# A change to a kernel

A Trainium2 kernel in raw Bass. Each change is traced through the code before it is run; then its result is given, and at the end why.

## The kernel

This version passes the check below. Parts that the changes do not touch are left out, as marked.

~~~python
from contextlib import ExitStack
import concourse.bass as bass
from concourse import mybir
F32 = mybir.dt.float32
F32R = mybir.dt.float32r
F16 = mybir.dt.float16
I32 = mybir.dt.int32
U16 = mybir.dt.uint16
ALU = mybir.AluOpType
ACT = mybir.ActivationFunctionType
AX = mybir.AxisListType
EPS = 1e-5
X_SCALE = 256.0
BIAS16 = 1024 + 32
def flamingo_block(nc, x, ctx_in, g_xattn, g_ffn, qweight, wscale, wzero, wbias, out):
    B, R, D = x.shape
    K = ctx_in.shape[1]
    N, WP = qweight.shape
    P = 128
    CH = D // P
    GW = K // 2
    assert K % 2 == 0 and GW <= 512 and R <= P
    ROWS = [P, P, GW - 2 * P] * 2
    FIRST = [0, P, 2 * P, GW, GW + P, GW + 2 * P]
    NT = len(ROWS)
    NCH = D // 512
    G4 = D // 4
    LAST = B - 1
    RING = 5
    HALVED = 5
    PAIRS = 3
    ORDER = [0, 1, 2, 5, 3, 4]
    LAST_ORDER = [3, 0, 5, 1, 4, 2]
    AHEAD = 3
    MW = GW + GW % 2
    NB = N // 512
    MT = -(-B * R // P)
    MROWS = [min(P, B * R - m * P) for m in range(MT)]
    RT = 4
    EARLY = (LAST * R) // P
    TAIL = MROWS[-1]
    STRIPS = P // 32
    assert TAIL <= 32 and CH % STRIPS == 0 and EARLY == MT - 2
    with ExitStack() as stack:
        def sb(name, shape, dt=F32):
            return stack.enter_context(nc.sbuf_tensor(name, shape, dt))
        def psum(name, shape):
            return stack.enter_context(nc.psum_tensor(name, shape, F32))
        def sem(name):
            return stack.enter_context(nc.semaphore(name))
        x1_dram = nc.dram_tensor("x1_scratch", (B, R, D), F32, kind="Internal").ap()
        rows_dram = nc.dram_tensor("rows_scratch", (B * R, D + 1), F32, kind="Internal").ap()
# ... lines 53 to 56 left out
        with ExitStack() as attention:
            qT = attention.enter_context(nc.sbuf_tensor("qT", [P, 2, CH, R], F32R))
            khi, klo = (attention.enter_context(nc.sbuf_tensor(name, [P, RING, MW], F32R)) for name in ("khi", "klo"))
        consts = sb("consts", [P, 3, D])
        sb("consts_rest", [P, 736])
        assert 3 * D + 736 >= 2 * CH * R + 2 * RING * MW + 32
        xa = sb("xa", [P, D + 8])
        xres = [sb(f"xres{k}", [P, D + 8]) for k in range(2)]
        E = sb("E", [P, 2, GW])
        ph = sb("ph", [P, 2, HALVED, R], F32R)
        pT = sb("pT", [P, R])
        ident = sb("ident", [P, P])
        ident16 = sb("ident16", [P, P], F16)
        fold = sb("fold", [P, 32])
        fold_r = sb("fold_r", [P, 32], F32R)
        stats = sb("stats", [P, 2, NCH, 6])
        mr = sb("mr", [P, 2, 2])
        ln = sb("ln", [P, 2, 4])
# ... lines 75 to 81 left out
        with ExitStack() as attention:
            vhi, vlo = (attention.enter_context(nc.sbuf_tensor(name, [P, PAIRS, D], F32R)) for name in ("vhi", "vlo"))
        with ExitStack() as ahead:
            parts_hi, parts_lo = (ahead.enter_context(nc.sbuf_tensor(name, [P, 512], F32R)) for name in ("parts_hi", "parts_lo"))
        late = sb("late", [P, 2 * PAIRS, D])
        def region(par, t, n=1, more=0):
            return raw[:, par, t:t + n, :].rearrange("p t d -> p (t d)")[:, 0:n * D + more]
        wraw = [region(0, 2 * k)[:, 0:WP].bitcast(I32) for k in range(2)]
        unp = [region(0, 1)[:, k * 1024:(k + 1) * 1024].bitcast(U16).rearrange("p (j g) -> p j g", j=4) for k in range(2)]
        WT = [region(0, 4, 2).bitcast(F16).rearrange("p (c n) -> p c n", c=CH),
              region(1, 3, 2).bitcast(F16).rearrange("p (c n) -> p c n", c=CH)]
        wn = [xa[:, k * 1024:(k + 1) * 1024].bitcast(F16) for k in range(2)]
        scB, bB, cB = (consts[:, k, :] for k in range(3))
        xrow = [xa[:, 0:D + 1], region(1, 2, 1, 1),
                late[:, 1:3, :].rearrange("p t d -> p (t d)")[:, D - 8:2 * D - 7]]
        XROW = [(0, 0), (0, 1), (1, 0), (0, 2), (2, 0), (1, 1), (0, 3)]
# ... lines 98 to 101 left out
        S = psum("S", [P, 2, 512])
        S0 = psum("S0", [P, 2, 512])
        pv = [psum(f"pv{n}", [P, 512]) for n in range(2)] + [S0[:, n, :] for n in range(2)]
        T = [psum(f"T{k}", [P, 512]) for k in range(2)] + pv[0:2]
        ACC = [S[:, 0, :], S[:, 1, :]] + [b[:, :] for b in pv[0:2]] + pv[2:]
        NA = len(ACC)
        s_raw = [[sem(f"s_raw{p}{t}") for t in range(NT)] for p in range(2)]
        PIECES = [[(0, 1), (1, 1), (2, 2)], [(0, 2), (2, 2)]]
        s_first = [[[sem(f"s_first{b}{g}{c}") for c in range(NCH)] for g in range(2)] for b in range(2)]
        s_xa0 = [sem(f"s_xa0{c}") for c in range(NCH)]
        s_xa = sem("s_xa")
        s_xres = [sem(f"s_xres{k}") for k in range(2)]
# ... lines 114 to 136 left out
        s_pvt = sem("s_pvt")
        s_pv = sem("s_pv")
        s_x1 = sem("s_x1")
        s_stat = [sem(f"s_stat{k}") for k in range(2)]
        s_aggr = [sem(f"s_aggr{k}") for k in range(2)]
# ... lines 142 to 149 left out
        s_vlo = sem("s_vlo")
# ... lines 151 to 153 left out
        s_hi = sem("s_hi")
        s_u1 = sem("s_u1")
        s_u = sem("s_u")
        s_tg = sem("s_tg")
        s_k = sem("s_k")
        s_consts = sem("s_consts")
        s_fold = sem("s_fold")
        s_strips = sem("s_strips")
        s_parts_hi, s_parts = sem("s_parts_hi"), sem("s_parts")
        s_fold_r = sem("s_fold_r")
        s_wn = sem("s_wn")
        s_wt = [sem(f"s_wt{k}") for k in range(RT)]
        s_y = sem("s_y")
        s_acc = sem("s_acc")
        s_e1 = sem("s_e1")
        s_e2 = sem("s_e2")
        s_mul = sem("s_mul")
        s_o = sem("s_o")
        s_last = sem("s_last")
        FILL = {}
        fills = [0] * len(T)
        def fill(kind, i, n, first=0):
            for f in range(first, first + n):
                k = f % 4 if kind == "S" or kind == "q" and i < 2 else f % 2
                FILL[kind, i, f] = k, fills[k]
                fills[k] += 1
        fill("q", 0, 4)
        fill("S", 0, 2 * CH)
        fill("q", 1, 4)
        for i in range(B):
            if i < LAST:
                fill("S", i + 1, 2 * CH)
                fill("P", i, 2)
            if i + 2 < B:
                fill("q", i + 2, 4)
            elif i < LAST:
                fill("x", 0, 2)
                fill("P", LAST, 2)
                fill("x", 0, 2, 2)
        for n in range(2):
            fill("W", n, 2)
        fill("x", 1, 4)
        for n in range(2, RT):
            fill("W", n, 2)
        fill("x", 2, 4)
        for m, n in ((3, RT), (4, RT + 1)):
            fill("x", m, 2)
            fill("W", n, 2)
            fill("x", m, 2, 2)
        fill("W", RT + 2, 2)
        fill("x", 5, 4)
        fill("x", 6, 1)
        fill("W", RT + 3, 2)
        def bank(kind, i, f):
            return FILL[kind, i, f]
        def w_tiles_after(nb, m):
            if m == 4 and nb + 2 < NB:
                return [(nb + 2) * RT]
            if m < RT - 1 and 1 <= nb < NB - 1:
                return [(nb + 1) * RT + m + 1]
            return []
        def tile(j):
            nb, p = divmod(j, MT)
            return nb, p if nb < NB - 1 or p < MT - 2 else 2 * MT - 3 - p
        def batches_for(m):
            return -(-min(B * R, (m + 1) * P) // R)
        def halved(b):
            return HALVED if b < LAST else PAIRS
        def lo_made(eng, b, t):
            eng.wait_ge(s_vlo, b * HALVED + t + 1)
        def x1_stored(eng, n):
            for k in range(2):
                eng.wait_ge(s_x1out[k], 16 * len(range(k, n, 2)))
        block = stack.enter_context(nc.Block())
        @block.sync
        def _(sp):
            def load_ctx(b, t):
                sp.dma_start(raw[0:ROWS[t], b % 2, t, 0:D], ctx_in[b, FIRST[t]:FIRST[t] + ROWS[t], :]).then_inc(s_raw[b % 2][t], 16)
            def used(b, t):
                if t < halved(b):
                    lo_made(sp, b, t)
                    if b == 0:
                        sp.wait_ge(s_scores, 1)
                else:
                    sp.wait_ge(s_pvt, b + 1)
            def next_x(b):
                k, u = bank("q", b - 1, 3)
                sp.wait_ge(s_turned[k], u + 1)
                sp.dma_start(xa[0:R, 0:D], x[b]).then_inc(s_xa, 16)
            def next_xres(i):
                if i >= 2:
                    sp.wait_ge(s_rowsout, 16 * (i - 1))
                sp.dma_start(xres[i % 2][0:R, 0:D], x[i]).then_inc(s_xres[i % 2], 16)
            def x1_out(i):
                sp.wait_ge(s_x1, i * NCH + NCH)
                sp.dma_start(x1_dram[i], xres[i % 2][0:R, 0:D]).then_inc(s_x1out[i % 2], 16)
            def rows_out(i):
                sp.wait_ge(s_rows, i + 1)
                src = xres[i % 2 if i < LAST else 1 - i % 2]
                sp.dma_start(rows_dram[i * R:(i + 1) * R, :], src[0:R, 0:D + 1]).then_inc(s_rowsout, 16)
            def piece(c):
                return slice(c * 512, (c + 1) * 512)
            for c in range(NCH):
                sp.dma_start(xa[0:R, piece(c)], x[0, :, piece(c)]).then_inc(s_xa0[c], 16)
            def context_pieces(b):
                for g in range(2):
                    for c, n in PIECES[g]:
                        if (b, g, c) == (0, 1, 2):
                            next_x(1)
                        cols = slice(c * 512, (c + n) * 512)
                        for t in range(3 * g, 3 * g + 3):
                            sp.dma_start(raw[0:ROWS[t], b, t, cols],
                                         ctx_in[b, FIRST[t]:FIRST[t] + ROWS[t], cols]).then_inc(s_first[b][g][c], 16)
            context_pieces(0)
            for k, g in enumerate((g_xattn, g_ffn)):
                sp.dma_start(gates[:, k:k + 1], g.partition_broadcast(P)).then_inc(s_gate, 16)
            context_pieces(1)
            for i in range(2):
                next_xres(i)
            for b in range(2, B):
                if b >= 3:
                    next_x(b)
                    x1_out(b - 3)
                if b >= 4:
                    rows_out(b - 4)
                for t in range(3):
                    used(b - 2, t)
                    load_ctx(b, t)
                if b >= 4:
                    next_xres(b - 2)
                for t in (3, 5, 4):
                    used(b - 2, t)
                    load_ctx(b, t)
            def load_w(n):
                if n >= 2:
                    sp.wait_ge(s_u, n - 1)
                sp.dma_start(wraw[n % 2], qweight[n * P:(n + 1) * P, :]).then_inc(s_w[n % 2], 16)
            def load_rows(m):
                if m == 0:
                    k, u = bank("q", LAST, 3)
                    sp.wait_ge(s_turned[k], u + 1)
                elif m == 4:
                    sp.wait_ge(s_pv, B * NCH)
                elif XROW[m][1]:
                    k, u = bank("x", XROW.index((XROW[m][0], XROW[m][1] - 1)), 3)
                    sp.wait_ge(s_turned[k], u + 1)
                if XROW[m][1]:
                    sp.wait_ge(s_rs, XROW.index((XROW[m][0], XROW[m][1] - 1)) + 1)
                sp.wait_ge(s_rowsout, 16 * batches_for(m))
                k, u = XROW[m]
                sp.dma_start(xrow[k][0:MROWS[m], :], rows_dram[m * P:m * P + MROWS[m], :]).then_inc(s_xrow[k], 16)
            def load_x1(j):
                nb, m = tile(j)
                r = MROWS[m]
                if j == 0:
                    x1_stored(sp, LAST)
                if nb == 0 and m == EARLY:
                    x1_stored(sp, B)
                if j >= 4:
                    sp.wait_ge(s_o, j - 3)
                sp.dma_start(x1t[j % 4][0:r, :], x1_rows[m * P:m * P + r, nb * 512:(nb + 1) * 512]).then_inc(s_x1t[j % 4], 16)
            load_rows(0)
            x1_out(LAST - 2)
            used(LAST - 1, 0)
            load_w(0)
            used(LAST - 1, 2)
            load_w(1)
            rows_out(LAST - 3)
            next_xres(LAST - 1)
            load_w(2)
            load_w(3)
            sp.wait_ge(s_scores, B)
            sp.dma_start(scB, wscale.rearrange("n o -> (n o)").partition_broadcast(P)).then_inc(s_scB, 16)
            sp.dma_start(bB, wbias.partition_broadcast(P)).then_inc(s_bB, 16)
            sp.dma_start(cB, wzero.rearrange("n o -> (n o)").partition_broadcast(P)).then_inc(s_cB, 16)
            load_rows(1)
            rows_out(LAST - 2)
            x1_out(LAST - 1)
            next_xres(LAST)
            used(LAST, 2)
            load_rows(2)
            load_w(RT)
            load_rows(3)
            load_w(RT + 1)
            rows_out(LAST - 1)
            load_rows(4)
            x1_out(LAST)
            for j in range(2):
                load_x1(j)
            load_w(RT + 2)
            rows_out(LAST)
            for j in range(2, 4):
                load_x1(j)
            load_w(RT + 3)
            load_rows(5)
            load_rows(6)
            for j in range(NB * MT - 1):
                    nb, m = tile(j)
                    r = MROWS[m]
                    sp.wait_ge(s_o, j + 1)
                    sp.dma_start(out_rows[m * P:m * P + r, nb * 512:(nb + 1) * 512], ot[j % 4][0:r, :]).then_inc(s_out[j % 4], 16)
                    if j + 4 < NB * MT:
                        load_x1(j + 4)
                    if nb == 0 and m in (1, 3):
                        load_w(2 * RT + m // 2)
                    for n in w_tiles_after(nb, m):
# ... lines 360 to 371 left out
        def _(pool):
# ... lines 373 to 379 left out
            pool.memset(fold[:, :], 0.0).then_inc(s_fold, 1)
            for k in range(STRIPS):
                pool.wait_ge(s_fold, k + 1)
                pool.affine_select(out=fold[:, :], in_=fold[:, :], compare_op=ALU.not_equal, fill=1.0,
# ... lines 384 to 408 left out
            def context_lo(b, t):
                r = ROWS[t]
                pool.wait_ge(s_vhi, b * HALVED + t + 1)
                k = (b * HALVED + t) % PAIRS
                pool.tensor_tensor(vlo[0:r, k, :], raw[0:r, b % 2, t, 0:D], vhi[0:r, k, :].bitcast(F32),
                                   ALU.subtract).then_inc(s_vlo, 1)
            def row_sums(m):
                k, u = XROW[m]
                pool.wait_ge(s_xrow[k], 16 * u + 16)
                pool.tensor_scalar(rs_all[0:MROWS[m], m:m + 1], xrow[k][0:MROWS[m], D:D + 1], -1.0, None, ALU.mult).then_inc(s_rs, 1)
            rstd(0, 0)
            rstd(0, 1)
            pool.wait_ge(s_q, NCH + 1)
            for t in range(PAIRS):
                context_lo(0, t)
            for i in range(B):
# ... lines 425 to 428 left out
                for t in range(PAIRS, halved(i)):
                    context_lo(i, t)
                if i >= 1 and i != LAST - 1:
                    rstd(1, i - 1)
                if i == LAST - 1:
# ... lines 434 to 442 left out
        @block.scalar
        def _(act):
            def copied(kind, i, f, dst, src, **how):
                k, u = bank(kind, i, f)
                act.wait_ge(s_turned[k], u + 1)
                act.activation(dst, src(T[k]), ACT.Copy, **how).then_inc(s_free[k], 1)
            def queries(b, fills=range(4)):
                for f in fills:
                    k, u = bank("q", b, f)
                    act.wait_ge(s_turned[k], u + 1)
                    act.activation(qT[:, 0, 4 * f:4 * f + 4, :], T[k][:, 0:4 * R].rearrange("p (c r) -> p c r", r=R),
                                   ACT.Copy).then_inc(s_qhi, 1)
            def keys_hi(b, between):
                for f in range(2 * CH):
                    if f in between:
                        between[f]()
                    k, u = bank("S", b, f)
                    act.wait_ge(s_turned[k], u + 1)
                    act.activation(khi[:, (b * 2 * CH + f) % RING, 0:GW], T[k][:, 0:GW], ACT.Copy).then_inc(s_khi, 1)
            def context_hi(b, t):
                n = b * HALVED + t
                if n >= PAIRS:
                    was, tile = divmod(n - PAIRS, HALVED)
                    if tile == ORDER[-1]:
                        act.wait_ge(s_pv, was * NCH + NCH)
                    else:
                        act.wait_ge(s_vused, was * (HALVED - 1) + tile + 1)
                act.activation(vhi[0:ROWS[t], n % PAIRS, :], raw[0:ROWS[t], b % 2, t, 0:D], ACT.Copy).then_inc(s_vhi, 1)
            def ln1_norm(b):
                act.wait_ge(s_rstd[0], b + 1)
                act.activation(xa[0:R, 0:D], xa[0:R, 0:D], ACT.Identity, bias=shift[0:R, 0:1], scale=mr[0:R, 0, 1:2]).then_inc(s_q, 1)
            def ln2_norm(b):
                act.wait_ge(s_rstd[1], b + 1)
                if b < LAST:
                    act.wait_ge(s_x1out[b % 2], 16 * (b // 2) + 16)
                else:
                    act.wait_ge(s_rowsout, 16 * LAST)
                dst = xres[b % 2 if b < LAST else 1 - b % 2]
                act.activation(dst[0:R, 0:D], xres[b % 2][0:R, 0:D], ACT.Identity, bias=shift[0:R, 1:2], scale=mr[0:R, 1, 1:2],
                               accum_out=dst[0:R, D:D + 1]).then_inc(s_rows, 1)
            def exps(b):
                if b >= 1:
                    k, u = bank("P", b - 1, 1)
                    act.wait_ge(s_turned[k], u + 1)
                act.wait_ge(s_nmax, b + 1)
                act.activation(E[0:R, :, :], (S if b else S0)[0:R, :, 0:GW], ACT.Exp, bias=soft[0:R, b % 2, 0:1],
                               scale=scale[0:R, b:b + 1] if b < 2 else 1.0, accum_out=soft[0:R, b % 2, 1:2]).then_inc(s_exp, 1)
            def probs(b):
                k, u = bank("P", b, 0)
                act.wait_ge(s_turned[k], u + 1)
                act.activation(ph[:, 0, 0:2, :], T[k][:, 0:2 * R].rearrange("p (t r) -> p t r", r=R), ACT.Copy)
                act.activation(ph[0:ROWS[2], 0, 2, :], T[k][0:ROWS[2], 2 * R:3 * R], ACT.Copy).then_inc(s_phi, 1)
                k, u = bank("P", b, 1)
                act.wait_ge(s_turned[k], u + 1)
                if 1 <= b < LAST:
                    act.wait_ge(s_pv, b * NCH)
                src = T[k][:, 0:2 * R].rearrange("p (t r) -> p t r", r=R)
                if b < LAST:
                    act.activation(pT[0:ROWS[5], :], T[k][0:ROWS[5], 2 * R:3 * R], ACT.Copy)
                    act.activation(ph[:, 0, 3:5, :], src, ACT.Copy).then_inc(s_phi, 1)
                else:
                    act.activation(E[:, :, 0:R], src, ACT.Copy).then_inc(s_phi, 1)
            def rows_hi(m, half):
                if m == 5:
                    x1_stored(act, B)
                r = MROWS[m]
                for f in (2 * half, 2 * half + 1):
                    k, u = bank("x", m, f)
                    act.wait_ge(s_turned[k], u + 1)
                    act.activation(xT[m][:, 0, 4 * f:4 * f + 4, :], T[k][:, :].rearrange("p (c r) -> p c r", r=r),
                                   ACT.Copy).then_inc(s_hi, 1)
            def tail_hi():
                k, u = bank("x", MT - 1, 0)
                act.wait_ge(s_turned[k], u + 1)
                act.activation(xT[MT - 1][:, 0, :, :], T[k][:, :].rearrange("p (c r) -> p c r", r=TAIL), ACT.Copy).then_inc(s_hi, 1)
            def weights(n):
                nb, rt = divmod(n, RT)
                for f in range(2):
                    copied("W", n, f, WT[nb % 2][:, 8 * f:8 * f + 8, rt * P:(rt + 1) * P],
                           lambda t: t[:, :].bitcast(F16).rearrange("p (c n) -> p c n", n=P), bias=-float(BIAS16))
            def weights_exact(n):
                if n >= 2 * RT + 2:
                    act.wait_ge(s_wt[(n - 2) % RT], 16 * ((n - 2) // RT - 1))
                act.wait_ge(s_u, n + 1)
                act.activation(wn[n % 2], unp[n % 2].rearrange("p j g -> p (j g)").bitcast(F16), ACT.Copy,
                               bias=-float(BIAS16)).then_inc(s_wn, 1)
            def weights_turned(n):
                nb, rt = divmod(n, RT)
                act.wait_ge(s_y, (nb - 1) * MT)
                act.wait_ge(s_wn, n - 2 * RT + 1)
                act.dma_start_transpose(WT[nb % 2][:, :, rt * P:(rt + 1) * P], wn[n % 2]).then_inc(s_wt[rt], 16)
            def strips(nb):
                if nb == 0:
                    act.wait_ge(s_fold, 1 + STRIPS)
                    act.activation(fold_r[:, :], fold[:, :], ACT.Copy).then_inc(s_fold_r, 1)
                else:
                    act.wait_ge(s_y, nb * MT)
                act.wait_ge(s_strips, nb + 1)
                j = nb * MT + MT - 1 - (nb == NB - 1)
                act.activation(parts_hi[:, :], ACC[j % NA][:, :], ACT.Copy).then_inc(s_parts_hi, 1)
            queries(0)
            keys_hi(0, {17: lambda: context_hi(0, 0), 24: lambda: context_hi(0, 1)})
            queries(1)
            act.dma_start(xa[0:R, 0:D], x[2]).then_inc(s_xa, 16)
            def first_exps():
                exps(0)
                act.wait_ge(s_gate, 32)
                act.activation(tg[:, 0:2], gates[:, :], ACT.Tanh).then_inc(s_tanh, 1)
            for i in range(LAST):
                between = {}
                if i == 0:
                    between[7] = first_exps
                    between[13] = lambda: context_hi(0, 2)
                if i >= 1:
                    between[6] = lambda: context_hi(i, 2)
                if i >= 2:
                    between[12] = lambda: ln2_norm(i - 2)
                keys_hi(i + 1, between)
                probs(i)
                exps(i + 1)
                if i + 2 < B:
                    ln1_norm(i + 2)
                context_hi(i, 3)
                context_hi(i, 4)
                context_hi(i + 1, 0)
                if i + 2 < B:
                    queries(i + 2)
                else:
                    lo_made(act, i, 3)
                    rows_hi(0, 0)
                    probs(LAST)
                    ln2_norm(i - 1)
                    rows_hi(0, 1)
                context_hi(i + 1, 1)
            context_hi(LAST, 2)
            weights(0)
            weights(1)
            rows_hi(1, 0)
            rows_hi(1, 1)
            weights(2)
            ln2_norm(LAST - 1)
            weights(3)
            for h in range(2):
                rows_hi(2, h)
            ln2_norm(LAST)
            rows_hi(3, 0)
            weights(RT)
            rows_hi(3, 1)
            rows_hi(4, 0)
            weights(RT + 1)
            rows_hi(4, 1)
            weights(RT + 2)
            for h in range(2):
                rows_hi(5, h)
            tail_hi()
            strips(0)
            weights(RT + 3)
            weights_exact(2 * RT)
            for nb in range(1, NB):
                if nb + 1 < NB:
                    weights_turned((nb + 1) * RT)
                for m in range(MT):
                    if m == MT - 2:
                        strips(nb)
                    for n in w_tiles_after(nb, m):
                        weights_exact(n)
                        if n % RT:
                            weights_turned(n)
        @block.vector
        def _(dve):
            def stats_piece(k, b, src, c):
                dve.bn_stats(stats[0:R, k, c, :], src[0:R, c * 512:(c + 1) * 512]).then_inc(s_stat[k], 1)
            def mean_and_variance(k, b):
                dve.wait_ge(s_stat[k], b * NCH + NCH)
                if k == 0 and b in (1, 2):
                    dve.wait_ge(s_rstd[0], b)
                if b >= 1:
                    dve.wait_ge(s_rows if k else s_q, b if k else NCH + b - 1)
                dve.bn_aggr(mr[0:R, k, :], stats[0:R, k, :, :].rearrange("p a b -> p (a b)")).then_inc(s_aggr[k], 1)
            def ln1_stats(b, c):
                if b == 0:
                    dve.wait_ge(s_xa0[c], 16)
                elif c == 0:
                    dve.wait_ge(s_xa, 16 * b)
                stats_piece(0, b, xa, c)
                if c == NCH - 1:
                    mean_and_variance(0, b)
            def centred(b):
                dve.wait_ge(s_aggr[0], b + 1)
                for p in [xa[0:R, c * 512:(c + 1) * 512] for c in range(NCH)] if b == 0 else [xa[0:R, 0:D]]:
                    dve.tensor_scalar(p, p, mr[0:R, 0, 0:1], None, ALU.subtract).then_inc(s_q, 1)
            def row_max(b):
                dve.wait_ge(s_scores, b + 1)
                nmax = soft[0:R, b % 2, 0:1]
                scores = S if b else S0
                if b >= 2:
                    dve.tensor_reduce(nmax, scores[0:R, :, 0:GW], AX.XY, ALU.max, negate=True).then_inc(s_nmax, 1)
                else:
                    dve.tensor_reduce(nmax, scores[0:R, :, 0:GW], AX.XY, ALU.max, negate=True).then_inc(s_max, 1)
                    dve.wait_ge(s_max, b + 1)
                    dve.wait_ge(s_rstd[0], b + 1)
                    dve.tensor_scalar(nmax, nmax, scale[0:R, b:b + 1], None, ALU.mult).then_inc(s_nmax, 1)
            def coef(b):
                dve.wait_ge(s_exp, b + 1)
                dve.reciprocal(soft[0:R, b % 2, 2:3], soft[0:R, b % 2, 1:2]).then_inc(s_rcp, 1)
                if b == 0:
                    dve.wait_ge(s_tanh, 1)
                dve.wait_ge(s_rcp, b + 1)
                dve.tensor_scalar(soft[0:R, b % 2, 3:4], soft[0:R, b % 2, 2:3], tg[0:R, 0:1], None, ALU.mult).then_inc(s_coef, 1)
            def residual(i):
                dve.wait_ge(s_xres[i % 2], 16 * (i // 2) + 16)
                dve.wait_ge(s_coef, i + 1)
                for n in range(NCH):
                    dve.wait_ge(s_pv, i * NCH + n + 1)
                    piece = xres[i % 2][0:R, n * 512:(n + 1) * 512]
                    dve.scalar_tensor_tensor(out=piece, in0=pv[n][0:R, :], scalar=soft[0:R, i % 2, 3:4], in1=piece,
                                             op0=ALU.mult, op1=ALU.add).then_inc(s_x1, 1)
            def ln2_stats(i):
                dve.wait_ge(s_x1, i * NCH + NCH)
                for c in range(NCH):
                    stats_piece(1, i, xres[i % 2], c)
                mean_and_variance(1, i)
            def probs_lo(b):
                k, u = bank("P", b, 0)
                dve.wait_ge(s_phi, 2 * b + 1)
                dve.tensor_tensor(ph[:, 1, 0:2, :], T[k][:, 0:2 * R].rearrange("p (t r) -> p t r", r=R),
                                  ph[:, 0, 0:2, :].bitcast(F32), ALU.subtract)
                dve.tensor_tensor(ph[0:ROWS[2], 1, 2, :], T[k][0:ROWS[2], 2 * R:3 * R], ph[0:ROWS[2], 0, 2, :].bitcast(F32),
                                  ALU.subtract).then_inc(s_free[k], 1)
                k, u = bank("P", b, 1)
                dve.wait_ge(s_phi, 2 * b + 2)
                if b == LAST:
                    dve.tensor_copy(pT[0:ROWS[5], :], T[k][0:ROWS[5], 2 * R:3 * R]).then_inc(s_free[k], 1)
                    return
                dve.tensor_tensor(ph[:, 1, 3:5, :], T[k][:, 0:2 * R].rearrange("p (t r) -> p t r", r=R),
                                  ph[:, 0, 3:5, :].bitcast(F32), ALU.subtract).then_inc(s_free[k], 1)
            def rows_lo(m, half):
                r = MROWS[m]
                for f in (2 * half, 2 * half + 1):
                    k, u = bank("x", m, f)
                    dve.wait_ge(s_hi, 4 * m + f + 1)
                    hi, lo = (xT[m][:, h, 4 * f:4 * f + 4, :] for h in range(2))
                    dve.tensor_tensor(lo, T[k][:, :].rearrange("p (c r) -> p c r", r=r), hi, ALU.subtract).then_inc(s_free[k], 1)
            def tail_lo():
                k, u = bank("x", MT - 1, 0)
                dve.wait_ge(s_hi, 4 * (MT - 1) + 1)
                hi, lo = (xT[MT - 1][:, h, :, :] for h in range(2))
                dve.tensor_tensor(lo, T[k][:, :].rearrange("p (c r) -> p c r", r=TAIL), hi, ALU.subtract).then_inc(s_free[k], 1)
# ... lines 691 to 710 left out
            def unpack(n):
                for k in range(5):
                    unpack_piece(n, k)
            def scale_and_bias():
                dve.wait_ge(s_scB, 16)
                dve.tensor_scalar(scB, scB, tg[:, 2:3], None, ALU.mult).then_inc(s_k, 1)
                dve.wait_ge(s_bB, 16)
                dve.tensor_scalar(bB, bB, tg[:, 1:2], None, ALU.mult).then_inc(s_consts, 1)
            def shares():
                dve.wait_ge(s_cB, 16)
                dve.wait_ge(s_k, 1)
                dve.scalar_tensor_tensor(out=cB, in0=cB, scalar=32.0, in1=scB, op0=ALU.subtract, op1=ALU.mult).then_inc(s_consts, 1)
            def before(j):
                nb, m = tile(j)
                r, cols, t = MROWS[m], slice(nb * 512, (nb + 1) * 512), x1t[j % 4]
                if j == 0:
                    dve.wait_ge(s_consts, 2)
                if nb == 0:
                    dve.wait_ge(s_rs, m + 1)
                dve.wait_ge(s_x1t[j % 4], 16 * (j // 4) + 16)
                dve.scalar_tensor_tensor(out=t[0:r, :], in0=cB[0:r, cols], scalar=rs_all[0:r, m:m + 1], in1=t[0:r, :],
                                         op0=ALU.mult, op1=ALU.add).then_inc(s_e1, 1)
                dve.wait_ge(s_e1, j + 1)
                dve.tensor_tensor(t[0:r, :], t[0:r, :], bB[0:r, cols], ALU.add).then_inc(s_e2, 1)
            def after(j):
# ... lines 736 to 741 left out
                for h in range(halves):
                    part, cols = slice(h * w, (h + 1) * w), slice(nb * 512 + h * w, nb * 512 + (h + 1) * w)
                    dve.wait_ge(s_y, j + 1 + h)
                    dve.tensor_tensor(o[0:r, part], ACC[(j + h) % NA][0:r, part], scB[0:r, cols], ALU.mult).then_inc(s_mul, 1)
# ... lines 746 to 748 left out
            def strips_lo(nb):
                j = nb * MT + MT - 1 - (nb == NB - 1)
                dve.wait_ge(s_parts_hi, nb + 1)
                dve.tensor_tensor(parts_lo[:, :], ACC[j % NA][:, :], parts_hi[:, :].bitcast(F32), ALU.subtract).then_inc(s_parts, 1)
            def queries_lo(b, fills=range(4)):
                for f in fills:
                    k, u = bank("q", b, f)
                    dve.wait_ge(s_qhi, 4 * b + f + 1)
                    dve.tensor_tensor(qT[:, 1, 4 * f:4 * f + 4, :], T[k][:, 0:4 * R].rearrange("p (c r) -> p c r", r=R),
                                      qT[:, 0, 4 * f:4 * f + 4, :].bitcast(F32), ALU.subtract).then_inc(s_free[k], 1)
            def keys_lo(b, between):
                for f in range(2 * CH):
                    if f in between:
                        between[f]()
                    k, u = bank("S", b, f)
                    slot = (b * 2 * CH + f) % RING
                    dve.wait_ge(s_khi, b * 2 * CH + f + 1)
                    dve.tensor_tensor(klo[:, slot, 0:GW], T[k][:, 0:GW], khi[:, slot, 0:GW].bitcast(F32),
                                      ALU.subtract).then_inc(s_free[k], 1)
            dve.memset(khi[:, :, GW:MW].bitcast(F32), 0.0).then_inc(s_pad, 1)
            dve.memset(klo[:, :, GW:MW].bitcast(F32), 0.0).then_inc(s_pad, 1)
            def pieces_of(b, first, step):
                return {first + step * c: lambda c=c: ln1_stats(b, c) for c in range(NCH)}
            def first_coef():
                coef(0)
                dve.tensor_scalar(tg[:, 2:3], tg[:, 1:2], 1.0 / X_SCALE, None, ALU.mult).then_inc(s_tg, 1)
                dve.wait_ge(s_tg, 1)
            for c in range(NCH):
                ln1_stats(0, c)
            centred(0)
# ... lines 779 to 825 left out
            before(1)
            after(1)
            unpack(RT + 3)
            before(2)
            after(2)
            before(3)
            rows_lo(5, 0)
            rows_lo(5, 1)
            tail_lo()
            for j in range(3, MT):
                if j == MT - 2:
                    strips_lo(0)
                for n in w_tiles_after(0, j):
                    unpack(n)
                before(j + 1)
                after(j)
            for nb in range(1, NB):
                for m in range(MT):
                    j = nb * MT + m
                    if m == MT - 2 - (nb == NB - 1):
                        strips_lo(nb)
                    for n in w_tiles_after(nb, m):
                        unpack(n)
                    if j + 1 < NB * MT:
                        before(j + 1)
                    after(j)
        @block.tensor
        def _(pe):
            def turn(kind, i, f, blocks):
                k, u = bank(kind, i, f)
                if u >= 1:
                    pe.wait_ge(s_free[k], u)
                for dst, src, n in blocks:
                    last = pe.transpose(dst(T[k]), src, ident[0:n, 0:n])
                last.then_inc(s_turned[k], 1)
            def written(kind, i, f):
                k, u = bank(kind, i, f)
                pe.wait_ge(s_free[k], u + 1)
            def at(j, width, r=P):
                return lambda t: t[0:r, j * width:(j + 1) * width]
            def queries(b, fills=range(4)):
                for f in fills:
                    if b == 0:
                        pe.wait_ge(s_q, f + 1)
                    elif f == 0:
                        pe.wait_ge(s_q, b + NCH)
                    turn("q", b, f, [(at(j, R), xa[0:R, (4 * f + j) * P:(4 * f + j + 1) * P], R) for j in range(4)])
            def scores(b, between={}):
                into = S if b else S0
                for f in range(2 * CH + AHEAD):
                    if f in between:
                        between[f]()
                    if f < 2 * CH:
                        g, c = divmod(f, CH)
                        if b < 2 and c % 4 == 0 and any(c == 4 * begin for begin, n in PIECES[g]):
                            pe.wait_ge(s_first[b][g][c // 4], 48)
                        elif b >= 2 and c == 0:
                            for t in range(3):
                                pe.wait_ge(s_raw[b % 2][3 * g + t], 16 * (b // 2))
                        if b >= 2 and f in (2, 3):
                            pe.wait_ge(s_x1, (b - 2) * NCH + f - 1)
                        turn("S", b, f, [(lambda s, t=t: s[:, t * P:t * P + ROWS[t]],
                                          raw[0:ROWS[t], b % 2, 3 * g + t, c * P:(c + 1) * P], ROWS[t]) for t in range(3)])
                    if f >= AHEAD:
                        e = f - AHEAD
                        g, c = divmod(e, CH)
                        slot = (b * 2 * CH + e) % RING
                        if e == 0:
                            if b >= 2:
                                pe.wait_ge(s_exp, b)
                            for d in range(2, 4):
                                written("q", b, d)
                        pe.wait_ge(s_khi, b * 2 * CH + e + 1)
                        for h in range(2):
                            pe.matmul(into[0:R, g, 0:MW], qT[:, h, c, :], khi[:, slot, :], start=(c == 0 and h == 0), stop=False)
                        written("S", b, e)
                        last = pe.matmul(into[0:R, g, 0:MW], qT[:, 0, c, :], klo[:, slot, :], start=False, stop=(c == CH - 1))
                last.then_inc(s_scores, 1)
            def probs(b):
                pe.wait_ge(s_exp, b + 1)
                for f in range(2):
                    turn("P", b, f, [(at(t, R, ROWS[t]), E[0:R, f, t * P:t * P + ROWS[t]], R) for t in range(3)])
            def attend(b, between={}):
                seen = set()
                for o, t in enumerate(ORDER if b < LAST else LAST_ORDER):
                    if o in between:
                        between[o]()
                    r = ROWS[t]
                    first, final = o == 0, o == NT - 1
                    f = t // 3
                    fresh = f not in seen
                    seen.add(f)
                    if fresh:
                        pe.wait_ge(s_phi, 2 * b + f + 1)
                    if t < halved(b):
                        lo_made(pe, b, t)
                        k = (b * HALVED + t) % PAIRS
                        passes = ((0, vhi), (0, vlo), (1, vhi))
                        if final:
                            written("P", b, f)
                            steps = [(a, n) for n in range(NCH) for a in range(3)]
                        else:
                            steps = [(a, n) for a in range(3) for n in range(NCH)]
                        for a, n in steps:
                            p, v = passes[a]
                            if (a, n) == (2, 0):
                                written("P", b, f)
                            if first and a == 0 and b >= 1:
                                pe.wait_ge(s_x1, (b - 1) * NCH + n + 1)
                            last = pe.matmul(pv[n][0:R, :], ph[0:r, p, t, :], v[0:r, k, n * 512:(n + 1) * 512],
                                             start=(first and a == 0), stop=(final and a == 2))
                            if final and a == 2:
                                last.then_inc(s_pv, 1)
                        if not final:
                            last.then_inc(s_vused, 1)
                    else:
                        if t == 5:
                            written("P", b, f)
                        p = pT[0:r, :] if t == 5 else E[0:r, t - 3, 0:R]
                        for n in range(NCH):
                            if first:
                                pe.wait_ge(s_x1, (b - 1) * NCH + n + 1)
                            last = pe.matmul(pv[n][0:R, :], p, raw[0:r, b % 2, t, n * 512:(n + 1) * 512],
                                             start=first, stop=final)
                            if final:
                                last.then_inc(s_pv, 1)
                        if t == 5:
                            last.then_inc(s_pvt, 1)
            def normed(m, fills):
                r = MROWS[m]
                if 0 in fills:
                    pe.wait_ge(s_xrow[XROW[m][0]], 16 * XROW[m][1] + 16)
                for f in fills:
                    n = 512 // r
                    turn("x", m, f, [(at(j, r), xrow[XROW[m][0]][0:r, 4 * gb * P + q:4 * (gb + 1) * P:4], r)
                                     for j in range(n) for q, gb in [divmod(n * f + j, G4 // P)]])
            def weights(n):
                if n == 0:
                    pe.wait_ge(s_id, 2)
                pe.wait_ge(s_u, n + 1)
                for f in range(2):
                    k, u = bank("W", n, f)
                    pe.wait_ge(s_free[k], u)
                    for c in range(8 * f, 8 * f + 8):
                        q, gb = divmod(c, G4 // P)
                        last = pe.transpose(T[k][:, :].bitcast(F16)[:, (c % 8) * P:(c % 8 + 1) * P],
                                            unp[n % 2][:, q, gb * P:(gb + 1) * P].bitcast(F16), ident16[:, :])
                    last.then_inc(s_turned[k], 1)
            def multiply(nb, m, between={}):
                j = nb * MT + m + (nb == NB - 1 and m == MT - 2)
                r = MROWS[m]
                if m == 0:
                    for f in range(2):
                        if nb < 2:
                            written("W", nb * RT + RT - 1, f)
                    if nb >= 2:
                        for k in range(RT):
                            pe.wait_ge(s_wt[k], 16 * (nb - 1))
                if nb == 0:
                    for f in (2, 3):
                        written("x", m, f)
                if j < 2:
                    pe.wait_ge(s_exp, B)
                elif j < NA:
                    pe.wait_ge(s_x1, LAST * NCH + j - 1)
                else:
                    pe.wait_ge(s_mul, j - NA + 1)
                pieces = 2 if j == NB * MT - 1 else 1
                w = 512 // pieces
                for k in range(pieces):
                    cols = slice(k * w, (k + 1) * w)
                    if k:
                        pe.wait_ge(s_mul, j + k - NA + 1)
                    for c in range(CH):
                        if c in between:
                            between[c]()
                        for h in range(2):
                            last = pe.matmul(ACC[(j + k) % NA][0:r, cols], xT[m][:, h, c, :], WT[nb % 2][:, c, cols],
                                             start=(c == 0 and h == 0), stop=(c == CH - 1 and h == 1))
                    last.then_inc(s_y, 1)
            def multiply_tail(nb):
                j = nb * MT + MT - 1 - (nb == NB - 1)
                if nb == 0:
                    written("x", MT - 1, 0)
                pe.wait_ge(s_mul, j - NA + 1)
                for c in range(0, CH, STRIPS):
                    for h in range(2):
                        for k in range(STRIPS):
                            last = pe.matmul(ACC[j % NA][32 * k:32 * k + TAIL, :], xT[MT - 1][:, h, c + k, :],
                                             WT[nb % 2][:, c + k, :], start=(c == 0 and h == 0),
                                             stop=(c == CH - STRIPS and h == 1), tile_position=(0, 32 * k))
                last.then_inc(s_strips, 1)
            def add_strips(nb):
                j = nb * MT + MT - 1 - (nb == NB - 1)
                pe.wait_ge(s_parts, nb + 1)
                if nb == 0:
                    pe.wait_ge(s_fold_r, 1)
                pe.matmul(ACC[j % NA][0:TAIL, :], fold_r[:, 0:TAIL], parts_hi[:, :], start=True, stop=False)
                pe.matmul(ACC[j % NA][0:TAIL, :], fold_r[:, 0:TAIL], parts_lo[:, :], start=False, stop=True).then_inc(s_y, 1)
            pe.wait_ge(s_id, 1)
            for _ in range(30):
                pe.transpose(T[0][:, 0:P], ident[:, :], ident[:, :])
            queries(0)
            pe.wait_ge(s_pad, 2)
            scores(0, {2 * CH: lambda: queries(1, (0, 1)), 2 * CH + 2: lambda: queries(1, (2,))})
            queries(1, (3,))
            for i in range(LAST):
                scores(i + 1, {2 * CH: lambda: probs(i)})
                if i + 2 < B:
                    attend(i, {4: lambda: queries(i + 2, (0, 1)), 5: lambda: queries(i + 2, (2, 3))})
                else:
                    attend(i, {3: lambda: normed(0, (0, 1)), 4: lambda: probs(LAST), 5: lambda: normed(0, (2, 3))})
            attend(LAST, {0: lambda: weights(0), 1: lambda: weights(1), 2: lambda: normed(1, (0, 1)),
# ... lines 1039 to 1047 left out
            for nb in range(1, NB):
                for m in range(MT - 1):
                    if m == MT - 2 - (nb == NB - 1):
                        multiply_tail(nb)
                    if m == MT - 2 and nb == NB - 1:
                        add_strips(nb)
                    multiply(nb, m)
                if nb < NB - 1:
                    add_strips(nb)
_INS = ["x", "ctx_4096", "g_xattn", "g_ffn", "L0_ffn_qweight", "L0_ffn_weight_scale", "L0_ffn_weight_zero_point", "L0_ffn_bias"]
def kernel(**inputs):
# ... lines 1059 to 1063 left out
    for name in _INS:
        a = np.ascontiguousarray(inputs[name])
        arrays[f"in_{name}"] = a
        args.append(nc.dram_tensor(f"in_{name}", a.shape, mybir.dt.from_np(a.dtype), kind="ExternalInput").ap())
    shape = np.asarray(inputs["x"]).shape
    args.append(nc.dram_tensor("out_y", shape, F32, kind="ExternalOutput").ap())
    flamingo_block(nc, *args)
    r = run_bass_kernel_spmd(nc, [arrays], core_ids=[0])
    return r.results[0]["out_y"]
~~~

## The check

Each version is built for the chip and then run in the instruction-level simulator with its race detector on. The run must end, and the outputs must be finite and agree with the reference within bounds. A version can fail by a data race, a semaphore race, a deadlock, NaN or inf, wrong values, a read of memory that it has not written, or a refusal by the build. The simulator fills memory that was never written with NaN and refuses most reads of bytes that still belong to an earlier tile. The race detector takes semaphore waits and drains, with what follows from them, as order. Queue order serves between TensorE's matmuls and transposes, except in the row-tile case below; on another engine it does not order a compute instruction's write after an earlier compute instruction's read, whatever the distance. It also counts as data races, when nothing orders them, two engines on one PSUM bank and 32-partition quadrant, reads included; two matmuls from different row tiles of one tiling mode into one bank and quadrant; and two Pool instructions in which different Q7 cores both read or both write the same 16 partitions, the cores being counted from each operand's start partition. A wait on an engine's compute instruction covers its earlier compute instructions. Most reads of SBUF or PSUM bytes last written under another tensor's name are refused, padding included.

## Change 1, to the kernel above

~~~diff
--- before.py
+++ after.py
@@ -923,19 +923,21 @@
                         passes = ((0, vhi), (0, vlo), (1, vhi))
                         if final:
                             written("P", b, f)
-                            steps = [(a, n) for n in range(NCH) for a in range(3)]
-                        else:
-                            steps = [(a, n) for a in range(3) for n in range(NCH)]
-                        for a, n in steps:
+                        for a, turn_ in [(a, s) for a in range(3) for s in range(STRIPS)]:
                             p, v = passes[a]
-                            if (a, n) == (2, 0):
+                            if (a, turn_) == (2, 0):
                                 written("P", b, f)
-                            if first and a == 0 and b >= 1:
-                                pe.wait_ge(s_x1, (b - 1) * NCH + n + 1)
-                            last = pe.matmul(pv[n][0:R, :], ph[0:r, p, t, :], v[0:r, k, n * 512:(n + 1) * 512],
-                                             start=(first and a == 0), stop=(final and a == 2))
-                            if final and a == 2:
-                                last.then_inc(s_pv, 1)
+                            for n in range(NCH):
+                                if first and a == 0 and turn_ == 0 and b >= 1:
+                                    pe.wait_ge(s_x1, (b - 1) * NCH + n + 1)
+                                low = 32 * ((turn_ + n) % STRIPS)
+                                high = min(low + 32, r)
+                                end = a == 2 and turn_ == STRIPS - 1
+                                last = pe.matmul(pv[n][0:R, :], ph[low:high, p, t, :], v[low:high, k, n * 512:(n + 1) * 512],
+                                                 start=(first and a == 0 and turn_ == 0), stop=(final and end),
+                                                 tile_position=(low, 0))
+                                if final and end:
+                                    last.then_inc(s_pv, 1)
                         if not final:
                             last.then_inc(s_vused, 1)
                     else:
~~~

### Trace

1. The diff has one hunk, inside `attend(b)`, in the branch `t < halved(b)`.
 - The `steps` lists go. For the final tile they were n-outer, otherwise a-outer. A loop over `(a, turn_)` with `turn_` in `range(STRIPS)`, then n in `range(NCH)`, replaces both.
 - The `written` wait moves to `(a, turn_) == (2, 0)`. The one under `if final:` stays.
 - The `s_x1` wait is now under `turn_ == 0`.
 - Each matmul is cut into 32-partition pieces of `ph` and `v` with `tile_position=(low, 0)`, into the same banks `pv[n]`.
 - `start`, `stop` and the `s_pv` increment now depend on `turn_`; the `s_vused` line is untouched.

2. Sizes. `STRIPS = P // 32` = 4. `PIECES` covers four 512-column pieces and `pv` has four entries, so NCH = 4, D = 2048 and CH = 16. `tail_hi` views 512 columns as `(c r)` with r = TAIL, so TAIL = 32. `XROW` has 7 entries, so MT = 7 and B*R = 800. B = 8, R = 100 satisfies `EARLY == MT - 2` (700 // 128 = 5). R and K are not printed, but with R = 100 the assert `3 * D + 736 >= 2 * CH * R + 2 * RING * MW + 32` gives 6880 >= 3232 + 10*MW, so MW is at most 364.

3. Can a piece be empty? `high = min(low + 32, r)`. For r = 128 the pieces are 0:32, 32:64, 64:96 and 96:128. For t = 2 or 5, r = GW - 256. The pieces are non-empty when r > 96, that is GW > 352. With the region sized so closely to MW near 364, GW in 353..364 fits, giving a last piece such as 96:105. The exact K is not printed, so this cannot be proved. It does not affect t = 0, which has 128 rows and comes first.

4. Are the operands legal? Both `ph[low:high, p, t, :]` and `v[low:high, k, ...]` start at partition 0, 32, 64 or 96, matching row position `low`. The output `pv[n][0:R, :]` starts at partition 0, matching column position 0. The Trainium skill's page on TensorE states that the row position follows where the operands start in SBUF and the column position where the output starts. Output width is 512 fp32, one bank. Dtypes stay F32R on both sides. `multiply_tail` already passes `tile_position` with no size, so the argument form is in use. Nothing printed makes the build refuse it.

5. Arithmetic coverage. For each a and n, `low = 32 * ((turn_ + n) % STRIPS)` takes all four values as `turn_` runs 0..3. For n = 0: 0, 32, 64, 96. For n = 3: 96, 0, 32, 64. Every contraction row is used once in each pass. `start` is set once per bank, on the first matmul there (turn 0, a = 0), whose `first_mm` clears the quadrants of partitions 0..R-1; the rest accumulate. `stop` falls on turn 3 of a = 2. If executed in strict order the sum is right.

6. Waits and counts. For t = 0, b >= 1, `s_x1` is awaited for n = 0..3 in turn 0, before each bank's first write, as before. `s_phi`, `s_vlo` and `written("P", b, f)` precede the first reads of the same passes: `vlo` is read at a = 1, after `lo_made`; `ph` part 1 is read at a = 2, after `written`. `s_pv` gets one increment per n at a = 2, turn 3, in order n = 0..3: four per batch, as `residual` expects with `i * NCH + n + 1`. `s_vused` gets one per non-final halved tile. For `b == LAST`, `halved` is 3, the order is 3, 0, 5, 1, 4, 2, and the final t = 2 is in this branch, so `s_pv` still gets four. No wait is lost and no cycle appears.

 The final tile's increments come later than with the n-outer order. Does anything PE must wait for depend on `s_pv` within the same tile? `residual` and `context_hi` wait on it from other engines, and PE waits for `s_x1` only in the next batch or stage. No deadlock.

7. Now the new access: which row tiles write one bank? First trip, b = 0, t = 0, a = 0:
 - turn 0: pv0 from row tile 0, pv1 from 32, pv2 from 64, pv3 from 96.
 - turn 1: pv0 from row tile 32, pv1 from 64, pv2 from 96, pv3 from 0.
 - turn 2: pv0 from 64, pv1 from 96, pv2 from 0, pv3 from 32.
 - turn 3: pv0 from 96, and so on.
 The rotation keeps four neighbouring matmuls in four different banks. Matmul 1 (row tile 0, pv0) and matmul 5 (row tile 32, pv0) write the same bank and the same quadrants, partitions 0..R-1, in one 32-row tiling mode.

8. Is there a wait between matmuls 1 and 5? In turns 0 and 1 at b = 0 the `s_x1` condition is false because `b >= 1` fails, and `(a, turn_) == (2, 0)` is false. No `wait_ge` is issued on PE, and matmuls 1..4 increment no semaphore. For b >= 1 the `s_x1` waits stand before turn 0's writes and concern an earlier batch, so they do not order turn 0 before turn 1 either.

9. Does queue order or rotation close it? The rule for the check gives TensorE queue order except in the row-tile case, and names two matmuls of different row tiles of one tiling mode in one bank and quadrant a data race when nothing orders them. The Trainium skill's page on PSUM says different row tiles cannot access one bank at the same time and that software must synchronise them. It reports the collision error at 4 or more fp32 columns; here there are 512. The TensorE page does record matmuls starting and ending in program order, about 4 ns apart when packed. Row tile 32 must also finish its pv1 matmul before taking pv0, so the rotation makes an actual overlap short or absent. That is timing, not a semaphore or drain, so the suspicion stands.

10. A middle trip, b = 3, t = 1, a = 1, turn 2: pv0 from row tile 64 follows turn 1's pv0 from row tile 32, again with no wait. In the last batch, t = 3 goes through the untiled branch and t = 0 then repeats the pattern. Readers are safe: `residual` waits on `s_pv`, and a wait on that matmul covers earlier ones.

11. Weighing. The sums, flags, counts and waits are sound. The one fault is structural and present on every schedule: in the first `attend(0)`, turns 0 and 1 write `pv[0]` from row tiles 0 and 32 with nothing but queue order between them. It comes before any effect on values. A remaining doubt is a build objection to short row pieces or an empty slice if GW were 352 or less, for which no printed line speaks. The forecast is a data race on a PSUM bank.

Verdict before the run: it fails with a data race (chance of passing: 6 in 100).

### Result

The version failed with a data race.

~~~text
PsumBankConflict: PSUM bank conflict (core 0): PE WRITE(pv0) and the earlier PE WRITE(pv0) both use PSUM bank 4, partitions 0-31, and nothing orders them: the earlier instruction is PE instruction #453 and engine PE is only synchronized with PE instructions through #440. PSUM collision: two Tensor Engine matmuls from different row tiles (stationary operands at SBUF partitions 0 and 32, tiling mode 32x128) write the same PSUM bank quadrant (partitions 0-99 and 0-99) without ordering. The PE array runs different row tiles of one tiling mode concurrently; on trn2 this is NRT error 1004 (PSUM_COLLISION) at 4 or more fp32 columns per matmul and silently wrong sums at 1-2 columns.
Prior Instruction I-3744 :  PE Matmult wait:S[s_vlo]>=1 out=[dt.float32@pv0_set:[[512, 100], [1, 512]]] in=[dt.float32r@vhi_set:[[6144, 32], [1, 512]], dt.float32r@ph_set:[[1000, 32], [1, 100]]] start_tensor_calc=True stop_tensor_calc=False tile_size=(32, 128) tile_position=(0, 0) 
Current Instruction I-3748 :  PE Matmult out=[dt.float32@pv0_set:[[512, 100], [1, 512]]] in=[dt.float32r@vhi_set+196608:[[6144, 32], [1, 512]], dt.float32r@ph_set+32000:[[1000, 32], [1, 100]]] start_tensor_calc=False stop_tensor_calc=False tile_size=(32, 128) tile_position=(32, 0) 
~~~

## Trying a fix

Steps 7 and 8 found it: PE instruction #453 (I-3744, row tile 0) and I-3748 (row tile 32) write pv0, bank 4, with PE synchronized only through #440. The repair tried here orders successive turns, passes and halved tiles by semaphore, keeping each turn's four row tiles unordered.

~~~diff
--- before.py
+++ after.py
@@ -136,4 +136,5 @@
         s_coef = sem("s_coef")
         s_pvt = sem("s_pvt")
+        s_turns = sem("s_turns")
         s_pv = sem("s_pv")
         s_x1 = sem("s_x1")
@@ -926,4 +927,8 @@
                         for a, turn_ in [(a, s) for a in range(3) for s in range(STRIPS)]:
                             p, v = passes[a]
+                            if a or turn_:
+                                pe.wait_ge(s_turns, (3 * STRIPS - 1) * (b * HALVED + t) + a * STRIPS + turn_)
+                            elif t:
+                                pe.wait_ge(s_vused, b * (HALVED - 1) + t)
                             if (a, turn_) == (2, 0):
                                 written("P", b, f)
@@ -937,4 +942,6 @@
                                                  start=(first and a == 0 and turn_ == 0), stop=(final and end),
                                                  tile_position=(low, 0))
+                                if n == NCH - 1 and not end:
+                                    last.then_inc(s_turns, 1)
                                 if final and end:
                                     last.then_inc(s_pv, 1)
~~~

Each turn waits for the last matmul of the turn before, which covers its earlier ones. Eleven increments per halved tile match the formula; s_vused joins tiles within a batch, and s_x1 already joins batches. Each wait counts only matmuls issued before it, so no deadlock is expected. Remaining risks are one more semaphore, the count of 418, and a fault that the first one hid, such as the short last row piece. Chance of passing: 86 in 100.

The patched version passed the check.

The pass confirms that semaphore order between turns, and between the halved tiles of a batch, removes the race; the two waits were not run apart, but the rule needs both, because turn 3 of tile 0 writes `pv[0]` from row tile 96 and turn 0 of tile 1 writes it from row tile 0. The patched version was not run on a chip. The fault is cured with more order than needed: the `s_turns` wait covers all four banks of the previous turn, so overlap between neighbouring turns is given up, while each turn keeps its four row tiles.

## Why change 1 failed

The rule that decides the case stands in the check: queue order serves between TensorE's matmuls and transposes, except between two matmuls from different row tiles of one tiling mode into one PSUM bank and quadrant. The Trainium skill's PSUM page agrees and leaves that synchronisation to software.

Before the change, each halved tile's matmul took its whole height without `tile_position`, so queue order was enough.

A chip is exposed too: that page reports error 1004 for such writes. How far the rotation keeps them apart in time was not measured, so step 9's view that an overlap is short or absent stays open.

The trace in hindsight. The forecast before the first run was right, and steps 7 and 8 decided it. Step 9 rightly declined to count the rotation as order. The message bears out R = 100, which step 2 had only inferred. The lower end of step 3's range for GW was a guess, because K is not printed. Steps 5 and 6 overlook the last batch: tile 3 comes first there, so the `start` flags and the `s_x1` waits stand in the untiled branch and not at t = 0. This does not touch the fault. The build objection left open in step 11 did not arise: the failing version reached the simulator, and the patched version, which keeps the same row pieces, passed.

To carry over. When matmuls from different row tiles of one tiling mode write the same PSUM bank and quadrant, look for an order between them by a semaphore wait or a drain, direct or through what follows from one; rotating the banks does not supply that order.
